# RWKV time mixing with a quantised feed-forward, pipelined over token tiles

A Trainium2 kernel in raw Bass, and a series of changes to it. Each change is traced through the code, then its result is given.

The kernel walks over tiles of 64 tokens of each batch element, and one `tile_step` works on four tiles at once: it mixes the inputs of j = i + 1, projects tile i, solves the recurrence of m = i - 1 and finishes n = i - 2. The tensor engine writes projections to the PSUM banks `fb`, the chunk systems and state steps to `rb`, and the output products to `ob`. The scalar engine copies and applies table functions, the vector engine does sums, transposes and masks, and GPSIMD does the remaining products and powers. Every engine runs its own instruction stream, and explicit semaphores order them; `count(i, per_tile, k)` gives the value to await as `i * per_tile + k`.

## The inputs

The reference program's inputs, by name, type and shape:

~~~text
L0_attn_x: float32 [2, 4096, 512]
L0_attn_time_maa_x: float32 [512]
L0_attn_time_maa: float32 [4, 1, 1, 512]
L0_attn_maa_w1: float32 [128, 512]
L0_attn_maa_w2: float32 [4, 32, 512]
L0_attn_decay_w1: float32 [64, 512]
L0_attn_decay_w2: float32 [64, 512]
L0_attn_aaa_w1: float32 [16, 512]
L0_attn_aaa_w2: float32 [16, 512]
L0_attn_kkk_w1: float32 [16, 512]
L0_attn_kkk_w2: float32 [16, 512]
L0_attn_gate_w1: float32 [128, 512]
L0_attn_gate_w2: float32 [128, 512]
L0_attn_ma_w1: float32 [16, 512]
L0_attn_ma_w2: float32 [16, 512]
L0_attn_mk_w1: float32 [16, 512]
L0_attn_mk_w2: float32 [16, 512]
L0_attn_time_decay: float32 [512]
L0_attn_time_faaaa: float32 [512]
L0_attn_time_aaaaa: float32 [512]
L0_attn_time_misc_a: float32 [512]
L0_attn_time_misc_k: float32 [512]
L0_attn_Wr: float32 [512, 512]
L0_attn_Wk: float32 [512, 512]
L0_attn_Wv: float32 [512, 512]
L0_attn_Wo: float32 [512, 512]
L0_attn_ln_w: float32 [512]
L0_attn_ln_b: float32 [512]
L0_ffn_weight_q: int8 [512, 512]
L0_ffn_weight_scale: float32 [512]
L0_ffn_bias: float32 [512]
~~~

## The kernel

This version passes the check below. Parts that the changes do not touch are left out, as marked.

~~~python
from contextlib import ExitStack
import concourse.bass as bass
from concourse import mybir
F32 = mybir.dt.float32
BF16 = mybir.dt.bfloat16
I32 = mybir.dt.int32
ALU = mybir.AluOpType
ACT = mybir.ActivationFunctionType
AX = mybir.AxisListType
P = 128
HS = 32
CHUNK = 32
HALF = CHUNK // 2
TB = 64
DECAY_SCALE = -0.6065306597126334
LN_EPS = 1e-5
GN_EPS = 64e-5
KK_FLOOR = 1e-24
SIG_FLOOR = 2.0 ** -60
SS_SCALE = 2.0 ** 20
LN_SS_SCALE = 20 * 0.6931471805599453
Q_EPS = 1e-6
ROUND = 1.5 * 2.0 ** 23
ONE_ROW = 96
def count(i, per_tile, k):
    return i * per_tile + k
def rwkv_ffn_kernel(nc, a, out):
    B, T, C = a["x"].shape
    KB = C // P
    QH = P // HS
    NC = TB // CHUNK
    G = KB * B * NC
    GS = KB * B
    TOK = B * TB
    W = KB * TOK
    NT = T // TB
    assert TOK == P and W == 512 and C % P == 0
    with ExitStack() as ctx:
        def sb(name, shape, dt=F32):
            return ctx.enter_context(nc.sbuf_tensor(name, shape, dt))
        def sem(name):
            return ctx.enter_context(nc.semaphore(name))
# ... lines 43 to 51 left out
        DEC, AAA, MA, KKK, MK = range(5)
# ... lines 53 to 77 left out
        XWA, XK, XV, XRG = range(4)
# ... lines 79 to 135 left out
        banks = [ctx.enter_context(nc.psum_tensor(f"bank{n}", [P, 512], F32)) for n in range(8)]
        fb, ob, rb = banks[:3], banks[3], banks[4:]
        MIX_BANK = (2, 0, 2, 2)
# ... lines 139 to 152 left out
        g_rs1, g_xm, g_k2, g_k3, g_k4, g_b0 = (sem(f"g_{n}") for n in "rs1 xm k2 k3 k4 b0".split())
        (p_sb, p_sk, p_p1, p_p2, p_p3, p_t3, p_t, p_rhs, p_u, p_s, p_g) = (
            sem(f"p_{n}") for n in "sb sk p1 p2 p3 t3 t rhs u s g".split())
        (v_pl, v_vraw, v_vsum, v_vT, v_qkT, v_rk, v_blT, v_klT, v_pm, v_mt, v_km, v_e, v_px, v_p1T, v_te1, v_t1, v_p2T, v_t2, v_p3T, v_te, v_t3, v_tx, v_teT, v_t,
         v_rhs, v_snew, v_state, v_rkv) = (
            sem(f"v_{n}") for n in
            "pl vraw vsum vT qkT rk blT klT pm mt km e px p1T te1 t1 p2T t2 p3T te t3 tx teT t rhs snew state rkv".split())
        a_p1, a_p2, a_p3, a_u, a_y, a_g = (sem(f"a_{n}") for n in "p1 p2 p3 u y g".split())
        g_bl, g_kl, g_qk, g_qkf, g_rkv, g_pt, g_ps, g_t0, g_sold = (sem(f"g_{n}") for n in "bl kl qk qkf rkv pt ps t0 sold".split())
        p_o, p_qT, p_ffn = (sem(f"p_{n}") for n in "o qT ffn".split())
        (v_ysqT, v_yvar, v_yrs, v_z1, v_z2, v_yg, v_x2, v_st2, v_x2n, v_qs, v_q1, v_q2, v_ffn) = (
# ... lines 164 to 183 left out
        LIN = 64
        assert R1 <= LIN and LIN + 2 * R2 <= ONE_ROW
        RG = a["maa_w2"].shape[1]
# ... lines 187 to 202 left out
        ALL_LOADED = 16 * (len(plain_loads) + len(padded_loads))
        N_ZEROED = 4
        block = ctx.enter_context(nc.Block())
        GH, SH = G // 2, GS // 2
        U_AT = SH * 3 * CHUNK
        def quad(h):
            return slice(HS * h, HS * h + HS)
        def half(h):
            return slice(GH * h, GH * h + GH)
        def step_half(h):
            return slice(SH * h, SH * h + SH)
        def pairs(bank):
            return bank[:].rearrange("p (g j t) -> p g j t", j=2, t=CHUNK)
        RHS, OUT, NEW = range(3)
        def stacked(bank, matrices):
            return bank[:, 0:GH * matrices * HALF].rearrange("p (g j t) -> p g j t", j=matrices, t=HALF)
        def step_bank(c, h):
            return rb[2 + h] if c == 0 else rb[h]
        def step_part(bank, part):
            return bank[:, 0:U_AT].rearrange("p (g j t) -> p g j t", j=3, t=CHUNK)[:, :, part, :]
        def solutions(bank):
            return bank[:, U_AT:].rearrange("p (g t) -> p g t", t=HS)
        def step(c, h):
            return 2 * c + h + 1
        STEPS = 2 * NC
        @block.sync
        def _(sp):
            def load_x(i):
                sp.wait_ge(v_xn, count(i, 1, 0))
                for b in range(B):
                    sp.dma_start(xin[b * TB:(b + 1) * TB, :], x_tiles[i, b]).then_inc(x_loaded, 16)
# ... lines 234 to 239 left out
            def store(m):
                sp.wait_ge(g_out, count(m, 1, 1))
                for b in range(B):
                    sp.dma_start(out_tiles[m, b], o_sb[b * TB:(b + 1) * TB, :]).then_inc(stored, 16)
# ... lines 244 to 264 left out
        def _(pool):
            steps = [0]
            def then(ins):
                steps[0] += 1
                ins.then_inc(pool_const, 1)
                pool.wait_ge(pool_const, steps[0])
# ... lines 271 to 284 left out
            def keep(t, base, per_row, per_col, compare=ALU.is_ge, fill=0.0):
                then(pool.affine_select(out=t, in_=t, compare_op=compare, fill=fill, base=base,
                                        pattern=[[per_col, t.shape[1]]], channel_multiplier=per_row))
# ... lines 288 to 303 left out
            def mul(out_, in0, in1):
                return nc.gpsimd.tensor_tensor(out_, in0, in1, ALU.mult)
            def add(out_, in0, in1):
                return nc.gpsimd.tensor_tensor(out_, in0, in1, ALU.add)
            def norm_rstd(i):
                pool.wait_ge(v_st1, count(i, 3, 3))
                nc.gpsimd.tensor_tensor(rs1[:, 1:2], rs1[:, 0:1], minus_half[:], ALU.pow).then_inc(g_rs1, 1)
            def mixed_inputs(i, first, last):
                for n in range(first, last + 1):
                    pool.wait_ge(v_xm, count(i, 4, n + 1))
                    add(xm[n][:], xm[n][:], xT[:, :, :, 1:]).then_inc(g_xm, 1)
            def key_gate(i):
                pool.wait_ge(v_k1, count(i, 1, 1))
                nc.gpsimd.tensor_tensor(kmod[:], gma[:], kmod[:], ALU.subtract).then_inc(g_k2, 1)
                pool.wait_ge(g_k2, count(i, 1, 1))
                pool.wait_ge(a_k, count(i, 1, 1))
                mul(kmod[:], kmod[:], kraw[:]).then_inc(g_k3, 1)
# ... lines 321 to 326 left out
            def score_parts(m, h):
# ... lines 328 to 333 left out
                add(pw[:, g, 2, :], pw[:, g, 0, :],
                    ident_half[:].unsqueeze(1).to_broadcast([P, GH, HALF])).then_inc(g_t0, 1)
            def enter(m):
                pool.wait_ge(v_pl, count(m, 1, 1))
# ... lines 338 to 341 left out
            def bonus(m):
                pool.wait_ge(v_q, count(m, 1, 1))
                mul(qk, aq[:, :, 1, :], kt[:]).then_inc(g_qk, 1)
# ... lines 345 to 348 left out
            def bonus_values(m):
                pool.wait_ge(v_rk, count(m, 1, 1))
                mul(qkT[:], vT_raw, rk[:].unsqueeze(2).to_broadcast([P, G, HS])).then_inc(g_rkv, 1)
# ... lines 352 to 356 left out
            def add_bonus(n):
                pool.wait_ge(v_z2, count(n, 1, 1))
                add(yc[:], yc[:], rkv[:]).then_inc(g_z3, 1)
            def norm2_rstd(n):
                pool.wait_ge(v_st2, count(n, 3, 3))
                nc.gpsimd.tensor_tensor(rs2[:, 1:2], rs2[:, 0:1], minus_half[:], ALU.pow).then_inc(g_rs2, 1)
            def residual_bias(n):
                add(x2b[:], xres[:], ffn_bias[:]).then_inc(g_x2b, 1)
# ... lines 365 to 368 left out
            def tile_step(i, mix=True, project=True, solve=True, finish=True):
# ... lines 370 to 390 left out
                if mix:
                    mixed_inputs(j, XWA, XK)
                if finish:
                    norm2_rstd(n)
# ... lines 395 to 416 left out
        def _(act):
            def run(out_, in_, func, **kw):
                return nc.scalar.activation(out_, in_, func, **kw)
# ... lines 420 to 427 left out
            def low_rank(i):
                act.wait_ge(p_lo, count(i, 1, 1))
                run(lo[:], fb[1][:, 0:TOK], ACT.Tanh).then_inc(a_lo, 1)
# ... lines 431 to 435 left out
            def gate_hidden(i):
                act.wait_ge(p_hg, count(i, 1, 1))
                run(hid[2][:], fb[1][:, 0:TOK], ACT.Tanh).then_inc(a_hg, 1)
            def keys(i):
                act.wait_ge(p_k, count(i, 1, 1))
                act.wait_ge(g_k4, count(i, 1, 0))
                run(kraw[:], fb[0][:], ACT.Copy).then_inc(a_k, 1)
# ... lines 443 to 454 left out
            def ma_gate(i):
                act.wait_ge(p_ma, count(i, 1, 1))
                run(gma[:], fb[1][:], ACT.Sigmoid).then_inc(a_ma, 1)
            def mk_gate(i):
                act.wait_ge(p_mk, count(i, 1, 1))
                run(gmk[:], fb[0][:], ACT.Sigmoid).then_inc(a_mk, 1)
            def log_sigmoid(i):
                act.wait_ge(v_sigc, count(i, 1, 1))
                run(lnsig[:], lnsig[:], ACT.Ln).then_inc(a_lnsig, 1)
            def log_squares(i):
                act.wait_ge(v_ss, count(i, 1, 1))
                run(kss[:], kss[:], ACT.Ln, scale=SS_SCALE).then_inc(a_lnss, 1)
# ... lines 467 to 474 left out
            def key_decay(i):
                act.wait_ge(v_wm, count(i, 1, 1))
                run(z[:], z[:], ACT.Exp).then_inc(a_ew, 1)
            def queries(i):
                act.wait_ge(p_r, count(i, 1, 1))
                act.wait_ge(v_q, count(i, 1, 0))
                run(r_raw, fb[1][:].rearrange("p (g t) -> p g t", t=CHUNK), ACT.Copy).then_inc(a_r, 1)
            def values(i):
                act.wait_ge(p_v, count(i, 1, 1))
                act.wait_ge(v_vraw, count(i, 1, 0))
                run(val[:], fb[2][:], ACT.Copy).then_inc(a_v, 1)
            def power(m, h, ready, done):
                act.wait_ge(ready, count(m, 2, h + 1))
                run(pw[:, half(h), 0, :], stacked(rb[h], 3)[:, :, 0, :], ACT.Copy).then_inc(done, 1)
            def power1(m, h):
                act.wait_ge(p_p1, count(m, 2, h + 1))
                act.wait_ge(g_t0, count(m, 2, h + 1))
                run(pw[:, half(h), 0, :], stacked(rb[h], 2)[:, :, 0, :], ACT.Copy).then_inc(a_p1, 1)
            def solution(m, c, h):
                act.wait_ge(p_u, count(m, STEPS, step(c, h)))
                run(u_sb[:, step_half(h)], solutions(step_bank(c, h)), ACT.Copy).then_inc(a_u, 1)
# ... lines 496 to 508 left out
            def log_variance(n):
                act.wait_ge(v_yvar, count(n, 1, 1))
                run(gn_var[:], gn_var[:], ACT.Ln, scale=1.0 / HS, bias=gn_eps[:]).then_inc(a_lnv, 1)
            def inverse_deviation(n):
                act.wait_ge(a_lnv, count(n, 1, 1))
                run(gn_var[:], gn_var[:], ACT.Exp, scale=-0.5).then_inc(a_rstd, 1)
# ... lines 515 to 518 left out
            def tile_step(i, mix=True, project=True, solve=True, finish=True):
# ... lines 520 to 537 left out
                if solve:
                    power(m, 0, p_p2, a_p2)
                    power(m, 1, p_p2, a_p2)
                if project:
                    log_squares(i)
                if solve:
                    power(m, 0, p_p3, a_p3)
                if mix:
                    front_transposed(j)
                if solve:
                    power(m, 1, p_p3, a_p3)
                if finish:
                    inverse_deviation(n)
                if project:
                    queries(i)
                    exponentials(i)
                    key_decay(i)
                    values(i)
                if mix:
                    low_rank(j)
# ... lines 558 to 588 left out
        def _(dve):
            V = nc.vector
            def tt(out_, in0, in1, op):
                return V.tensor_tensor(out_, in0, in1, op)
            def by_chunk(t):
                return t[:].rearrange("p (g t) -> p g t", t=CHUNK)
# ... lines 595 to 625 left out
            def removal_keys(i):
                dve.wait_ge(p_kkk, count(i, 1, 1))
                dve.wait_ge(a_k, count(i, 1, 1))
                tt(kk[:], fb[1][:], kraw[:], ALU.add).then_inc(v_kk, 1)
            def decay_sums(i):
                dve.wait_ge(a_sig, count(i, 1, 1))
                V.tensor_scalar(lnsig[:], sig[:], SIG_FLOOR, None, ALU.max).then_inc(v_sigc, 1)
                V.tensor_tensor_scan(cum[:], chunk_reset[:], sig[:], 0.0, ALU.mult, ALU.add).then_inc(v_cum, 1)
            def key_norm(i):
                dve.wait_ge(a_sq, count(i, 1, 1))
                V.transpose(by_chunk(rn), by_chunk(sq)).then_inc(v_sqT, 1)
                dve.wait_ge(v_sqT, count(i, 1, 1))
                V.tensor_reduce(kss[:], by_chunk(rn), AX.X, ALU.add).then_inc(v_kss, 1)
                dve.wait_ge(v_kss, count(i, 1, 1))
                V.tensor_scalar(kss[:], kss[:], KK_FLOOR, None, ALU.max).then_inc(v_ss, 1)
            def key_gate(i):
                dve.wait_ge(a_ma, count(i, 1, 1))
                dve.wait_ge(g_k4, count(i, 1, 0))
                V.scalar_tensor_tensor(kmod[:], gma[:], -1.0, ga[:], ALU.add, ALU.mult).then_inc(v_k1, 1)
            def key_decay(i):
                dve.wait_ge(a_lnsig, count(i, 1, 1))
                tt(z[:], z[:], lnsig[:], ALU.min).then_inc(v_w, 1)
                dve.wait_ge(v_w, count(i, 1, 1))
                dve.wait_ge(a_mk, count(i, 1, 1))
                V.scalar_tensor_tensor(z[:], z[:], -0.5, gmk[:], ALU.add, ALU.mult).then_inc(v_wm, 1)
# ... lines 651 to 664 left out
                dve.wait_ge(a_p, count(i, 1, 1))
                dve.wait_ge(p_rhs, count(i, STEPS, 0))
                tt(aq[:, :, 0, :], by_chunk(kk), pdec[:, :, 0:CHUNK], ALU.mult).then_inc(v_a, 1)
                dve.wait_ge(a_r, count(i, 1, 1))
                tt(aq[:, :, 1, :], r_raw, pdec[:, :, 1:], ALU.mult).then_inc(v_q, 1)
            def enter(m):
                dve.wait_ge(a_p, count(m, 1, 1))
                V.tensor_copy(plast[:].unsqueeze(2), pdec[:, :, CHUNK:]).then_inc(v_pl, 1)
            def token_major_values(m):
                dve.wait_ge(a_v, count(m, 1, 1))
                V.transpose(vT_raw, by_chunk(val)).then_inc(v_vraw, 1)
                dve.wait_ge(v_vraw, count(m, 1, 1))
                V.tensor_reduce(v_sum[:], vT_raw, AX.X, ALU.add).then_inc(v_vsum, 1)
                dve.wait_ge(v_vsum, count(m, 1, 1))
                V.scalar_tensor_tensor(vT[:], v_sum[:].unsqueeze(2).to_broadcast([P, G, HS]), -1.0 / HS, vT_raw,
                                       ALU.mult, ALU.add).then_inc(v_vT, 1)
            def token_major_keys(m):
                dve.wait_ge(g_kl, count(m, 1, 1))
                V.transpose(km[:, :, 2, :], kl).then_inc(v_klT, 1)
                dve.wait_ge(g_bl, count(m, 1, 1))
                V.transpose(pm[:, :, 2, :], bl).then_inc(v_blT, 1)
            def masked(out_, bank, mask):
                return tt(out_.rearrange("p g j t -> p g (j t)"),
                          bank[:].rearrange("p (g j) -> p g j", j=2 * CHUNK),
                          mask[:].rearrange("p j t -> p (j t)").unsqueeze(1).to_broadcast([P, GH, 2 * CHUNK]),
                          ALU.mult)
            def scores_b(m, h):
                dve.wait_ge(p_sb, count(m, 2, h + 1))
                V.transpose(mt[:, half(h)], pairs(rb[h])[:, :, 0, :]).then_inc(v_mt, 1)
                tt(pw[:, half(h), 1, :], pairs(rb[h])[:, :, 0, HALF:],
                   mask_half[:, 0:HALF].unsqueeze(1).to_broadcast([P, GH, HALF]), ALU.mult).then_inc(v_e, 1)
                masked(pm[:, half(h), 0:2, :], rb[h], mask_b).then_inc(v_pm, 1)
            def scores_k(m, h):
                dve.wait_ge(p_sk, count(m, 2, h + 1))
                masked(km[:, half(h), 0:2, :], rb[2 + h], mask_k).then_inc(v_km, 1)
            def spread(out_, stacked_):
                return tt(out_.rearrange("p g (a t) -> p g a t", a=2),
                          stacked_.unsqueeze(2).to_broadcast([P, GH, 2, HALF]),
                          mask_half[:].rearrange("p (a t) -> p a t", a=2).unsqueeze(1).to_broadcast(
                              [P, GH, 2, HALF]), ALU.mult)
            POWER1, POWER2, POWER3 = range(3)
            def transpose_power(m, h, k, ready, done):
                dve.wait_ge(ready, count(m, 2, h + 1))
                spread(px[:, half(h)], pw[:, half(h), 0, :]).then_inc(v_px, 1)
                dve.wait_ge(v_px, count(m, 6, 2 * k + h + 1))
                V.transpose(pt[:, half(h)], px[:, half(h)]).then_inc(done, 1)
            def first_power(m, h):
                transpose_power(m, h, POWER1, a_p1, v_p1T)
                tt(pw[:, half(h), 1, :], stacked(rb[h], 2)[:, :, 1, :], pw[:, half(h), 1, :],
                   ALU.add).then_inc(v_te1, 1)
            def next_power(m, h, k, copied, transposed, sums):
                transpose_power(m, h, k, copied, transposed)
                tt(pw[:, half(h), 1:3, :], stacked(rb[h], 3)[:, :, 1:3, :], pw[:, half(h), 1:3, :],
                   ALU.add).then_inc(sums, 1)
            def half_inverse(m, h):
                dve.wait_ge(p_t3, count(m, 2, h + 1))
                tt(te[:, half(h), HALF:], stacked(rb[h], 2)[:, :, 0, :], pw[:, half(h), 1, :], ALU.add).then_inc(v_te, 1)
                tt(pw[:, half(h), 2, :], stacked(rb[h], 2)[:, :, 1, :], pw[:, half(h), 2, :], ALU.add).then_inc(v_t3, 1)
                dve.wait_ge(v_te, count(m, 2, h + 1))
                V.transpose(pt[:, half(h)], te[:, half(h)]).then_inc(v_teT, 1)
                dve.wait_ge(v_t3, count(m, 2, h + 1))
                spread(tx[:, half(h)], pw[:, half(h), 2, :]).then_inc(v_tx, 1)
            def inverse(m, h):
                dve.wait_ge(p_t, count(m, 2, h + 1))
                dve.wait_ge(v_tx, count(m, 2, h + 1))
                tt(tx[:, half(h), HALF:], stacked(rb[h], 1)[:, :, 0, :], tx[:, half(h), HALF:], ALU.add).then_inc(v_t, 1)
            def right_hand_sides(m, c, h):
                dve.wait_ge(p_rhs, count(m, STEPS, step(c, h)))
                V.transpose(rhs_sb[:, step_half(h)], step_part(step_bank(c, h), RHS)).then_inc(v_rhs, 1)
            def update_state(m, c, h):
                s = step_half(h)
                dve.wait_ge(p_s, count(m, STEPS, step(c, h)))
                V.transpose(s_new[:, s], step_part(step_bank(c, h), NEW)).then_inc(v_snew, 1)
                dve.wait_ge(v_snew, count(m, STEPS, step(c, h)))
                dve.wait_ge(g_sold, count(m, STEPS, step(c, h)))
                tt(state[(c + 1) % 2][:, s], s_new[:, s], s_old[:, s], ALU.add).then_inc(v_state, 1)
            def bonus_sums(m):
                dve.wait_ge(g_qkf, count(m, 1, 1))
                V.tensor_reduce(rk[:], qkT[:], AX.X, ALU.add).then_inc(v_rk, 1)
            def bonus_rows(m):
                dve.wait_ge(g_qk, count(m, 1, 1))
                V.transpose(qkT[:], qk).then_inc(v_qkT, 1)
            def bonus(m):
                dve.wait_ge(g_rkv, count(m, 1, 1))
                dve.wait_ge(g_z3, count(m, 1, 0))
                V.transpose(by_chunk(rkv), qkT[:]).then_inc(v_rkv, 1)
            def head_variance(n):
                dve.wait_ge(a_ysq, count(n, 1, 1))
                V.transpose(by_chunk(gn_rstd), by_chunk(ysq)).then_inc(v_ysqT, 1)
                dve.wait_ge(v_ysqT, count(n, 1, 1))
                V.tensor_reduce(gn_var[:], by_chunk(gn_rstd), AX.X, ALU.add).then_inc(v_yvar, 1)
            def head_norm(n):
                dve.wait_ge(a_rstd, count(n, 1, 1))
                V.transpose(by_chunk(gn_rstd), gn_var[:].unsqueeze(2).to_broadcast([P, G, CHUNK])).then_inc(v_yrs, 1)
                dve.wait_ge(v_yrs, count(n, 1, 1))
                tt(yc[:], y_sb[:], gn_rstd[:], ALU.mult).then_inc(v_z1, 1)
                dve.wait_ge(v_z1, count(n, 1, 1))
                for k in range(KB):
                    c = slice(k * TOK, (k + 1) * TOK)
                    ins = V.tensor_scalar(yc[:, c], yc[:, c], ln_w[:, k:k + 1], ln_b[:, k:k + 1], ALU.mult,
                                          ALU.add)
                ins.then_inc(v_z2, 1)
# ... lines 767 to 778 left out
                V.bn_aggr(mv2[:], bn2[:]).then_inc(v_st2, 1)
                dve.wait_ge(v_st2, count(n, 3, 2))
                V.tensor_scalar(rs2[:, 0:1], mv2[:, 1:2], LN_EPS, None, ALU.add).then_inc(v_st2, 1)
            def quantiser(n):
                dve.wait_ge(g_rs2, count(n, 1, 1))
                V.tensor_scalar(x2n[:], xres[:], mv2[:, 0:1], rs2[:, 1:2], ALU.subtract, ALU.mult).then_inc(v_x2n, 1)
                dve.wait_ge(v_x2n, count(n, 1, 1))
                V.tensor_reduce(qs[:, 0:1], x2n[:], AX.X, ALU.max, apply_absolute_value=True).then_inc(v_qs, 1)
                dve.wait_ge(v_qs, count(n, 3, 1))
                V.tensor_scalar(qs[:, 1:2], qs[:, 0:1], Q_EPS, 1.0 / 127.0, ALU.max, ALU.mult).then_inc(v_qs, 1)
                dve.wait_ge(v_qs, count(n, 3, 2))
                V.reciprocal(qs[:, 2:3], qs[:, 1:2]).then_inc(v_qs, 1)
            def quantised_rows(n):
                dve.wait_ge(v_qs, count(n, 3, 3))
                V.tensor_scalar(x2n[:], x2n[:], qs[:, 2:3], ROUND, ALU.mult, ALU.add).then_inc(v_q1, 1)
                dve.wait_ge(v_q1, count(n, 1, 1))
                V.tensor_scalar(q_bf[:], x2n[:], ROUND, 127.0, ALU.subtract, ALU.min).then_inc(v_q2, 1)
            def feed_forward(n):
                dve.wait_ge(p_ffn, count(n, 1, 1))
                V.scalar_tensor_tensor(o_sb[:], ob[:], qs[:, 1:2], ffn_scale[:], ALU.mult,
                                       ALU.mult).then_inc(v_ffn, 1)
            def tile_step(i, mix=True, project=True, solve=True, finish=True):
                j, m, n = i + 1, i - 1, i - 2
                if solve:
                    enter(m)
                if mix:
                    norm_input(j)
                if finish:
                    head_variance(n)
                if solve:
                    token_major_values(m)
                    scores_b(m, 0)
                if project:
                    removal_keys(i)
                if solve:
                    scores_b(m, 1)
                if mix:
                    normalised(j)
                if solve:
                    scores_k(m, 0)
                    scores_k(m, 1)
                if project:
                    decay_sums(i)
                if solve:
                    bonus_rows(m)
                    first_power(m, 0)
                if project:
                    key_norm(i)
                if solve:
                    first_power(m, 1)
                if project:
                    key_gate(i)
                if solve:
                    token_major_keys(m)
                    next_power(m, 0, POWER2, a_p2, v_p2T, v_t1)
                    next_power(m, 1, POWER2, a_p2, v_p2T, v_t1)
                    next_power(m, 0, POWER3, a_p3, v_p3T, v_t2)
                    next_power(m, 1, POWER3, a_p3, v_p3T, v_t2)
                if project:
                    key_decay(i)
                if mix:
                    shift_mix(j)
                if solve:
                    bonus_sums(m)
                    half_inverse(m, 0)
                    half_inverse(m, 1)
                if finish:
                    head_norm(n)
                if project:
                    removal_directions(i)
                if finish:
                    gate_heads(n)
                if mix:
                    mixed_inputs(j, XWA, XWA)
                if solve:
                    inverse(m, 0)
                    inverse(m, 1)
                    right_hand_sides(m, 0, 0)
                    bonus(m)
                    right_hand_sides(m, 0, 1)
                if mix:
                    mixed_inputs(j, XK, XK)
                if project:
                    undecayed(i)
                if finish:
                    residual(n)
                if mix:
                    mixed_inputs(j, XV, XV)
                if solve:
                    update_state(m, 0, 0)
                    update_state(m, 0, 1)
                if finish:
                    quantiser(n)
                if solve:
                    right_hand_sides(m, 1, 0)
                    right_hand_sides(m, 1, 1)
                if finish:
                    quantised_rows(n)
                if mix:
                    mixed_inputs(j, XRG, XRG)
                if project:
                    decayed(i)
                if solve:
                    for h in range(2):
                        update_state(m, 1, h)
# ... lines 884 to 900 left out
        def _(pe):
# ... lines 902 to 913 left out
            def systems(groups):
                return [(n, g, quad(h)) for n, g in groups for h in range(QH)]
            def half_systems(h):
                return systems([(n, GH * h + n) for n in range(GH)])
            def part_of(all_systems, part):
                size = len(all_systems) // 2
                return all_systems[part * size:(part + 1) * size]
            def step_systems(c, h):
                return systems([(j, (SH * h + j) * NC + c) for j in range(SH)])
            def hold():
                pe.sem_inc(pe_turns, 1)
# ... lines 925 to 930 left out
            def low_rank(i):
                pe.wait_ge(v_mix, count(i, 1, 1))
                pe.wait_ge(a_r, count(i, 1, 0))
                full(fb[1], w_maa1, mix, [0]).then_inc(p_lo, 1)
            def mixed_input(i, n, blocks):
                if blocks[0] == 0:
                    if n == XWA:
                        pe.wait_ge(a_lo, count(i, 1, 1))
                        pe.wait_ge(a_v, count(i, 1, 0))
                    if n == XV:
                        pe.wait_ge(v_xm, count(i, 4, XWA + 1))
                    if n == XRG:
                        pe.wait_ge(v_xm, count(i, 4, XV + 1))
                ins = second(fb[MIX_BANK[n]], w_maa2[:, (1, 2, 3, 0)[n], :], lo, blocks)
                if blocks[-1] == KB - 1:
                    ins.then_inc(p_xm, 1)
            def hidden(i, n):
                x, w = ((xm[XWA], w_hwa), (xm[XK], w_hk))[n]
                pe.wait_ge(g_xm, count(i, 4, n + 1))
                if n == 1:
                    pe.wait_ge(a_hg, count(i, 1, 0))
                full(fb[n], w, x, [0]).then_inc(p_hid, 1)
            def keys(i, blocks):
                if blocks[0] == 0:
                    pe.wait_ge(a_hid, count(i, 2, 1))
                    pe.wait_ge(g_xm, count(i, 4, XK + 1))
                ins = full(fb[0], w_k, xm[XK], blocks)
                if blocks[-1] == KB - 1:
                    ins.then_inc(p_k, 1)
# ... lines 960 to 995 left out
                    ins.then_inc(p_r, 1)
            def gate_hidden(i):
                pe.wait_ge(a_r, count(i, 1, 1))
                full(fb[1], w_gate1, xm[XRG], [0]).then_inc(p_hg, 1)
            def values(i, blocks):
                if blocks[0] == 0:
                    pe.wait_ge(g_xm, count(i, 4, XV + 1))
                    pe.wait_ge(a_sig, count(i, 1, 1))
                ins = full(fb[2], w_v, xm[XV], blocks)
                if blocks[-1] == KB - 1:
                    ins.then_inc(p_v, 1)
            def output_gate(m, blocks):
                if blocks[0] == 0:
                    pe.wait_ge(a_hg, count(m, 1, 1))
                ins = second(fb[0], w_gate2, hid[2], blocks)
                if blocks[-1] == KB - 1:
                    ins.then_inc(p_g, 1)
            def scores(bank, h, part, keys_):
                for n, g, q in part_of(half_systems(h), part):
                    ins = mm(bank[q, 64 * n:64 * n + 64], keys_[q, g, :],
                             aq[q, g].rearrange("p j t -> p (j t)"), start=True, stop=True)
                return ins
            def scores_b(m, h, part):
                if h == 0 and part == 0:
                    pe.wait_ge(v_q, count(m, 1, 1))
                    pe.wait_ge(a_y, count(m, STEPS, 0))
                    hold()
                ins = scores(rb[h], h, part, bt)
                if part == 1:
                    ins.then_inc(p_sb, 1)
            def scores_k(m, h, part):
                if h == 0 and part == 0:
                    pe.wait_ge(v_k, count(m, 1, 1))
                    hold()
                ins = scores(rb[2 + h], h, part, kt)
                if part == 1:
                    ins.then_inc(p_sk, 1)
            def power1(m, h, part):
                if part == 0:
                    pe.wait_ge(g_pt, count(m, 2, h + 1))
                    pe.wait_ge(g_ps, count(m, 2, h + 1))
                    hold()
                for n, g, q in part_of(half_systems(h), part):
                    ins = mm(rb[h][q, CHUNK * n:CHUNK * (n + 1)], pt[q, g, :],
                             pw[q, g, 0:2].rearrange("p j t -> p (j t)"), start=True, stop=True)
                if part == 1:
                    ins.then_inc(p_p1, 1)
            def square_and_apply(m, h, part, transposed, sums, done):
                if part == 0:
                    pe.wait_ge(transposed, count(m, 2, h + 1))
                    pe.wait_ge(sums, count(m, 2, h + 1))
                    hold()
                for n, g, q in part_of(half_systems(h), part):
                    ins = mm(rb[h][q, 3 * HALF * n:3 * HALF * (n + 1)], pt[q, g, :],
                             pw[q, g].rearrange("p j t -> p (j t)"), start=True, stop=True)
                if part == 1:
                    ins.then_inc(done, 1)
            def power2(m, h, part):
                if part == 0:
                    pe.wait_ge(g_t0, count(m, 2, h + 1))
                square_and_apply(m, h, part, v_p1T, v_te1, p_p2)
            def power3(m, h, part):
                square_and_apply(m, h, part, v_p2T, v_t1, p_p3)
            def half_inverse(m, h, part):
                if part == 0:
                    pe.wait_ge(v_p3T, count(m, 2, h + 1))
                    pe.wait_ge(v_t2, count(m, 2, h + 1))
                    hold()
                for n, g, q in part_of(half_systems(h), part):
                    ins = mm(rb[h][q, CHUNK * n:CHUNK * (n + 1)], pt[q, g, :],
                             pw[q, g, 1:3].rearrange("p j t -> p (j t)"), start=True, stop=True)
                if part == 1:
                    ins.then_inc(p_t3, 1)
            def inverse(m, h, part):
                if part == 0:
                    pe.wait_ge(v_teT, count(m, 2, h + 1))
                    pe.wait_ge(v_t3, count(m, 2, h + 1))
                    hold()
                for n, g, q in part_of(half_systems(h), part):
                    ins = mm(rb[h][q, HALF * n:HALF * (n + 1)], pt[q, g, :], pw[q, g, 2, :], start=True, stop=True)
                if part == 1:
                    ins.then_inc(p_t, 1)
            def from_values(m, c, h, part):
                bank = step_bank(c, h)
                if part == 0:
                    if h == 0:
                        pe.wait_ge(v_klT, count(m, 1, 1))
                    pe.wait_ge(v_km, count(m, 2, h + 1))
                    if c == 1:
                        pe.wait_ge(v_t, count(m, 2, h + 1))
                    hold()
                for j, g, q in part_of(step_systems(c, h), part):
                    mm(bank[q, 3 * CHUNK * j:3 * CHUNK * (j + 1)], vT[q, g, :], km[q, g].rearrange("p j t -> p (j t)"),
                       start=(j == 0), stop=False, skip_group_check=True)
            def from_state(m, c, h):
                bank, old = step_bank(c, h), state[c % 2]
                pe.wait_ge(v_state, count(m, STEPS, step(c, h)))
                hold()
                for j, g, q in step_systems(c, h):
                    ins = mm(bank[q, 3 * CHUNK * j:3 * CHUNK * j + 2 * CHUNK], old[q, SH * h + j, :],
                             aq[q, g].rearrange("p j t -> p (j t)"), start=False, stop=False, skip_group_check=True)
                ins.then_inc(p_rhs, 1)
            def solve_step(m, c, h):
                bank = step_bank(c, h)
                pe.wait_ge(v_t, count(m, 2, h + 1))
                pe.wait_ge(v_rhs, count(m, STEPS, step(c, h)))
                hold()
                for j, g, q in step_systems(c, h):
# ... lines 1104 to 1106 left out
            def from_solutions(m, c, h):
# ... lines 1108 to 1116 left out
                ins.then_inc(p_s, 1)
            def project_out(n, blocks):
                if blocks[0] == 0:
                    pe.wait_ge(v_yg, count(n, 1, 1))
                    pe.wait_ge(v_ffn, count(n, 1, 0))
                for k in blocks:
                    ins = mm(ob[:], yc[:, k * TOK:(k + 1) * TOK], w_o[:, k, :], start=(k == 0), stop=(k == KB - 1))
                if blocks[-1] == KB - 1:
                    ins.then_inc(p_o, 1)
# ... lines 1126 to 1136 left out
            def tile_step(i, mix=True, project=True, solve=True, finish=True):
# ... lines 1138 to 1160 left out
                    a_gate(i, [2, 3])
                if solve:
                    scores_k(m, 0, 0)
                if project:
                    ma_gate(i, [0, 1])
                if solve:
                    scores_k(m, 0, 1)
                if project:
                    ma_gate(i, [2, 3])
                    mk_gate(i, [0, 1])
                if solve:
                    scores_k(m, 1, 0)
                if project:
                    mk_gate(i, [2, 3])
                if solve:
                    scores_k(m, 1, 1)
                    power1(m, 0, 0)
                if project:
                    queries(i, [0])
                if solve:
                    power1(m, 0, 1)
                if mix:
                    transposed_input(j)
                if project:
                    queries(i, [1])
                if solve:
                    power1(m, 1, 0)
                    power1(m, 1, 1)
                if project:
                    queries(i, [2])
                if solve:
                    power2(m, 0, 0)
                if project:
                    queries(i, [3])
                if solve:
                    power2(m, 0, 1)
                    power2(m, 1, 0)
                if project:
                    values(i, [0])
                if solve:
                    power2(m, 1, 1)
                if project:
                    values(i, [1])
                if solve:
                    power3(m, 0, 0)
                    power3(m, 0, 1)
                if project:
                    values(i, [2])
                if solve:
                    power3(m, 1, 0)
                if project:
                    values(i, [3])
                if solve:
                    power3(m, 1, 1)
                    half_inverse(m, 0, 0)
                if mix:
                    low_rank(j)
                if solve:
                    half_inverse(m, 0, 1)
                if mix:
                    mixed_input(j, XWA, [0, 1])
                if solve:
                    half_inverse(m, 1, 0)
                    half_inverse(m, 1, 1)
                    from_values(m, 0, 0, 0)
                if mix:
                    mixed_input(j, XWA, [2, 3])
                    mixed_input(j, XK, [0, 1])
                if solve:
                    from_values(m, 0, 0, 1)
                if mix:
                    mixed_input(j, XK, [2, 3])
                if solve:
                    from_values(m, 0, 1, 0)
                    from_values(m, 0, 1, 1)
                    inverse(m, 0, 0)
                if finish:
                    project_out(n, [0])
                if solve:
                    inverse(m, 0, 1)
                if finish:
                    project_out(n, [1])
                if solve:
                    inverse(m, 1, 0)
                    inverse(m, 1, 1)
                if finish:
                    project_out(n, [2])
                if solve:
                    from_state(m, 0, 0)
                if finish:
                    project_out(n, [3])
                if solve:
                    from_state(m, 0, 1)
                    from_values(m, 1, 0, 0)
                if mix:
                    mixed_input(j, XV, [0, 1])
                if solve:
                    from_values(m, 1, 0, 1)
                if mix:
                    mixed_input(j, XV, [2, 3])
                    pe.wait_ge(v_xm, count(j, 4, XK + 1))
                if solve:
                    output_gate(m, [0, 1])
                    solve_step(m, 0, 0)
                    solve_step(m, 0, 1)
                    from_values(m, 1, 1, 0)
                    output_gate(m, [2, 3])
                    from_values(m, 1, 1, 1)
                if project:
                    gate_hidden(i)
                if solve:
                    from_solutions(m, 0, 0)
                    from_solutions(m, 0, 1)
                if mix:
                    mixed_input(j, XRG, [0, 1])
                    mixed_input(j, XRG, [2, 3])
                if solve:
                    pe.wait_ge(a_g, count(m, 1, 1))
                if mix:
                    hidden(j, 0)
                if solve:
                    from_state(m, 1, 0)
                    from_state(m, 1, 1)
                    solve_step(m, 1, 0)
                if finish:
                    quantised(n)
                if mix:
                    hidden(j, 1)
                if solve:
                    solve_step(m, 1, 1)
                    from_solutions(m, 1, 0)
                    from_solutions(m, 1, 1)
                if finish:
                    feed_forward(n)
            pe.wait_ge(loaded, ALL_LOADED)
            pe.wait_ge(const_done, 2)
            tile_step(-1, project=False, solve=False, finish=False)
            tile_step(0, solve=False, finish=False)
            tile_step(1, finish=False)
            with pe.Fori(2, NT - 1) as i:
                tile_step(i)
# ... lines 1302 to 1304 left out
def kernel(**inputs):
# ... lines 1306 to 1308 left out
    def turned(v):
        return np.ascontiguousarray(np.asarray(v).T)
    def by_channel(v):
        v = np.asarray(v)
        v = v.reshape(*v.shape[:-1], v.shape[-1] // P, P)
        return np.ascontiguousarray(np.moveaxis(v, -1, 0))
# ... lines 1315 to 1329 left out
    for n, v in laid.items():
        arrays[f"in_{n}"] = v
        args[n] = nc.dram_tensor(f"in_{n}", v.shape, mybir.dt.from_np(v.dtype), kind="ExternalInput").ap()
    out = nc.dram_tensor("out", laid["x"].shape, F32, kind="ExternalOutput").ap()
# ... lines 1334 to 1337 left out
~~~

## The check

Each version is built for the chip and then run in the instruction-level simulator with its race detector on. The run must end, and the outputs must be finite and agree with the reference within bounds. A version can fail by a data race (a PSUM bank conflict among them), a semaphore race, a deadlock, NaN or inf, wrong values, a read of memory that it has not written, or a refusal by the build. The simulator fills memory that was never written with NaN and refuses most reads of bytes that still belong to an earlier tile.

## Change 1, to the kernel above

~~~diff
--- before.py
+++ after.py
@@ -709,13 +709,15 @@
                 dve.wait_ge(v_px, count(m, 6, 2 * k + h + 1))
                 V.transpose(pt[:, half(h)], px[:, half(h)]).then_inc(done, 1)
             def first_power(m, h):
-                transpose_power(m, h, POWER1, a_p1, v_p1T)
+                dve.wait_ge(p_p1, count(m, 2, h + 1))
                 tt(pw[:, half(h), 1, :], stacked(rb[h], 2)[:, :, 1, :], pw[:, half(h), 1, :],
                    ALU.add).then_inc(v_te1, 1)
-            def next_power(m, h, k, copied, transposed, sums):
-                transpose_power(m, h, k, copied, transposed)
+                transpose_power(m, h, POWER1, a_p1, v_p1T)
+            def next_power(m, h, k, product, copied, sums, done):
+                dve.wait_ge(product, count(m, 2, h + 1))
                 tt(pw[:, half(h), 1:3, :], stacked(rb[h], 3)[:, :, 1:3, :], pw[:, half(h), 1:3, :],
                    ALU.add).then_inc(sums, 1)
+                transpose_power(m, h, k, copied, done)
             def half_inverse(m, h):
                 dve.wait_ge(p_t3, count(m, 2, h + 1))
                 tt(te[:, half(h), HALF:], stacked(rb[h], 2)[:, :, 0, :], pw[:, half(h), 1, :], ALU.add).then_inc(v_te, 1)
@@ -823,6 +825,7 @@
                     bonus_rows(m)
                     first_power(m, 0)
                 if project:
+                    decay_sums(i)
                     key_norm(i)
                 if solve:
                     first_power(m, 1)
@@ -830,10 +833,10 @@
                     key_gate(i)
                 if solve:
                     token_major_keys(m)
-                    next_power(m, 0, POWER2, a_p2, v_p2T, v_t1)
-                    next_power(m, 1, POWER2, a_p2, v_p2T, v_t1)
-                    next_power(m, 0, POWER3, a_p3, v_p3T, v_t2)
-                    next_power(m, 1, POWER3, a_p3, v_p3T, v_t2)
+                    next_power(m, 0, POWER2, p_p2, a_p2, v_t1, v_p2T)
+                    next_power(m, 1, POWER2, p_p2, a_p2, v_t1, v_p2T)
+                    next_power(m, 0, POWER3, p_p3, a_p3, v_t2, v_p3T)
+                    next_power(m, 1, POWER3, p_p3, a_p3, v_t2, v_p3T)
                 if project:
                     key_decay(i)
                 if mix:
@@ -1040,10 +1043,10 @@
                              pw[q, g, 0:2].rearrange("p j t -> p (j t)"), start=True, stop=True)
                 if part == 1:
                     ins.then_inc(p_p1, 1)
-            def square_and_apply(m, h, part, transposed, sums, done):
+            def square_and_apply(m, h, part, transposed, inverse_so_far, done):
                 if part == 0:
                     pe.wait_ge(transposed, count(m, 2, h + 1))
-                    pe.wait_ge(sums, count(m, 2, h + 1))
+                    pe.wait_ge(inverse_so_far, count(m, 2, h + 1))
                     hold()
                 for n, g, q in part_of(half_systems(h), part):
                     ins = mm(rb[h][q, 3 * HALF * n:3 * HALF * (n + 1)], pt[q, g, :],
@@ -1051,9 +1054,7 @@
                 if part == 1:
                     ins.then_inc(done, 1)
             def power2(m, h, part):
-                if part == 0:
-                    pe.wait_ge(g_t0, count(m, 2, h + 1))
-                square_and_apply(m, h, part, v_p1T, v_te1, p_p2)
+                square_and_apply(m, h, part, v_p1T, g_t0, p_p2)
             def power3(m, h, part):
                 square_and_apply(m, h, part, v_p2T, v_t1, p_p3)
             def half_inverse(m, h, part):
~~~

The change puts the sums of `first_power` and `next_power` ahead of their transposes, drops `power2`'s wait on `v_te1`, and adds a call of `decay_sums(i)` before `key_norm(i)`. Two things are to be checked: whether `power2` reads `pw` only after the sum counted by `v_te1` has landed, and whether every write of `lnsig` and increment of `v_sigc` matches what `log_sigmoid` and `key_decay` expect.

In `first_power` the sum into `pw[:, half(h), 1, :]` is issued ahead of the `spread` and of the `V.transpose` that raises `v_p1T`. The vector queue is a strict FIFO, and the transpose waits on `v_px`, which the `spread` behind the sum raises. `v_p1T` therefore covers the sum, and `power2` reads it finished.

`decay_sums(i)` now runs twice per tile. Both calls wait only on `a_sig` at `count(i, 1, 1)`, and both write `lnsig`. With `solve=False` only the scan lies between these two writes, and no wait covers the first write: the two writes of `lnsig` race. A chip is harmed too, since the first `v_sigc` frees `log_sigmoid`, and the second write can replace the logarithm that `key_decay` reads. `v_sigc` gains 2 per tile against 1 awaited.

The moved sum no longer waits on `a_p1`, so it can read `rb[h]` together with the scalar engine's `power1`, a collision by the Trainium skill's "PSUM — Partial Sum Buffer". A tile without `solve` has no `first_power` and meets `lnsig` first.

Verdict: it fails with a data race.

Result: the version failed with a data race.

~~~text
RaceCondition: Single-core race (core 0)
WRITE(lnsig) without proper synchronization with prior op WRITE(lnsig) which is DVE instruction #36, but this WRITE is only synchronized with DVE instructions through #34.
Prior Instruction I-1084 : DVE TensorScalarPtr wait:S[a_sig]>=1 out=[dt.float32@lnsig_set:[[512, 128], [1, 512]]] in=[dt.float32@sig_set:[[512, 128], [1, 512]], 0.0000000000000000008673617379884035] op0=AluOpType.max reverse0=False op1=AluOpType.bypass reverse1=False apply_transpose=False is_tensor_scalar_addr=False is_scalar_tensor_tensor=False is_tensor_tensor_scan=False negate_second_output=False  update:S[v_sigc]++1
[cut]
~~~

## Change 2, to the kernel above

~~~diff
--- before.py
+++ after.py
@@ -1205,21 +1205,18 @@
                     power3(m, 0, 0)
                     power3(m, 0, 1)
                 if project:
+                    values(i, [1])
                     values(i, [2])
                 if solve:
                     power3(m, 1, 0)
-                if project:
-                    values(i, [3])
-                if solve:
                     power3(m, 1, 1)
                     half_inverse(m, 0, 0)
+                if project:
+                    values(i, [3])
                 if mix:
                     low_rank(j)
                 if solve:
                     half_inverse(m, 0, 1)
-                if mix:
-                    mixed_input(j, XWA, [0, 1])
-                if solve:
                     half_inverse(m, 1, 0)
                     half_inverse(m, 1, 1)
                     from_values(m, 0, 0, 0)
~~~

The change issues `values(i, [1])` also before `values(i, [2])`, moves `values(i, [3])` behind `half_inverse(m, 0, 0)`, and takes out the call `mixed_input(j, XWA, [0, 1])` there. Two things are to be checked: whether `fb[2]` holds each value block complete when `p_v` is raised, and whether all four XWA blocks are written to `fb[2]` after the waits on `a_lo` and `a_v`.

`values` raises `p_v` only where `blocks[-1] == KB - 1`, and `KB` is 4, so only the call with `[3]` raises it. Blocks 0, 1, 1 and 2 stand ahead of that call, and matmuls complete in program order. `p_v` still follows all four blocks, once per tile.

`mixed_input` awaits `a_lo` and `a_v` only under `if blocks[0] == 0`. For `XWA` that was the call with `[0, 1]`; the remaining `[2, 3]` awaits nothing. In `tile_step(-1, project=False, solve=False, finish=False)` it directly follows `low_rank(j)`. The last matmul of `low_rank` raises `p_lo`, and the scalar engine then writes `lo` by `ACT.Tanh`. `p_lo` covers tensor work only up to that matmul, while the `XWA` matmuls behind it read `lo`. Nothing orders that read against the write of `lo`: a data race.

Blocks 0 and 1 of `XWA` also never reach `fb[2]`, though `p_xm` is raised. That shows only to a later reader of `p_xm`; the race on `lo` stands right behind the first `p_lo`.

Verdict: it fails with a data race.

Result: the version failed with a data race.

~~~text
RaceCondition: Single-core race (core 0)
WRITE(lo) without proper synchronization with prior op READ(lo) which is PE instruction #10, but this WRITE is only synchronized with PE instructions through #8.
Prior Instruction I-2013 :  PE Matmult out=[dt.float32@bank2_set+384:[[512, 128], [1, 128]]] in=[dt.float32@lo_set:[[128, 128], [1, 128]], dt.float32@w_maa2_set+896:[[2048, 128], [1, 128]]] start_tensor_calc=True stop_tensor_calc=True tile_size=(128, 128) tile_position=(0, 0)  update:S[p_xm]++1
Current Instruction I-605 : ACT Activation wait:S[p_lo]>=1 out=[dt.float32@lo_set:[[128, 128], [1, 128]]] in=[dt.float32@bank1_set:[[512, 128], [1, 128]], 0, 1, 0] func=ActivationFunctionType.Tanh  update:S[a_lo]++1
~~~

## Change 3, to the kernel above

~~~diff
--- before.py
+++ after.py
@@ -1238,20 +1238,17 @@
                     project_out(n, [0])
                 if solve:
                     inverse(m, 0, 1)
-                if finish:
-                    project_out(n, [1])
-                if solve:
                     inverse(m, 1, 0)
                     inverse(m, 1, 1)
                 if finish:
+                    project_out(n, [1])
                     project_out(n, [2])
                 if solve:
                     from_state(m, 0, 0)
-                if finish:
-                    project_out(n, [3])
-                if solve:
                     from_state(m, 0, 1)
                     from_values(m, 1, 0, 0)
+                if finish:
+                    project_out(n, [3])
                 if mix:
                     mixed_input(j, XV, [0, 1])
                 if solve:
~~~

The change issues `project_out(n, [1])` after both `inverse(m, 1, ...)` parts and `project_out(n, [3])` after `from_values(m, 1, 0, 0)`. Two things are to be checked: whether the accumulation in `ob` runs from its first to its last block with no other write to that bank between, and whether no wait ahead of the later `p_o` increment depends on work that itself follows `p_o`.

`project_out` writes `ob`, which is `banks[3]`, with `start=(k == 0)` and `stop=(k == KB - 1)`. Between its blocks now stand `inverse` on `rb[0]` and `rb[1]`, `from_state(m, 0, h)` on `rb[2]` and `rb[3]`, and `from_values(m, 1, 0, 0)` on `rb[0]`. `rb` is `banks[4:]`, and a `start` clears written-bits only in its own bank. The blocks stay in the order 0 to 3, so the sum in `ob` is whole.

The calls with `[1]` and `[3]` hold no wait. Newly ahead of `p_o` are the waits of `from_state(m, 0, 1)` and `from_values(m, 1, 0, 0)`. The latter's `v_klT` and `v_km` counts were already awaited by `from_values(m, 0, 0, 0)`. Its `v_t` at 2m + 1 comes from the vector engine's `inverse(m, 0)`, issued ahead of `residual(n)` and needing `p_t` from earlier matmuls. `v_state` at 4m + 2 cannot need `update_state(m, ...)`, whose `p_s` is raised later in both orders; earlier increments supply it. Nothing in this list needs this tile's `p_o`, so no circle closes.

Verdict: it passes the check.

Result: the version passed the check.

## Change 4, to the kernel above

~~~diff
--- before.py
+++ after.py
@@ -1224,16 +1224,16 @@
                     half_inverse(m, 1, 1)
                     from_values(m, 0, 0, 0)
                 if mix:
+                    mixed_input(j, XWA, [0, 1])
                     mixed_input(j, XWA, [2, 3])
                     mixed_input(j, XK, [0, 1])
                 if solve:
                     from_values(m, 0, 0, 1)
-                if mix:
-                    mixed_input(j, XK, [2, 3])
-                if solve:
                     from_values(m, 0, 1, 0)
                     from_values(m, 0, 1, 1)
                     inverse(m, 0, 0)
+                if mix:
+                    mixed_input(j, XK, [2, 3])
                 if finish:
                     project_out(n, [0])
                 if solve:
~~~

The change adds a call `mixed_input(j, XWA, [0, 1])` just before `mixed_input(j, XWA, [2, 3])` and moves `mixed_input(j, XK, [2, 3])` behind `inverse(m, 0, 0)`. Two things are to be checked: whether `fb[2]` holds each XWA block exactly once summed when `p_xm` is raised, and whether nothing the tensor engine awaits before the XK increment of `p_xm` depends on that increment.

`mixed_input(j, XWA, [0, 1])` is issued twice, each time awaiting `a_lo` at j + 1 and `a_v` at j; the second time both are already met. Before the first call `fb[2]` held the values of tile i, so in the passing kernel that call replaces its columns rather than adding to them. The same code with the same `lo` and weights replaces them again with the same numbers. `p_xm` rises only for `blocks[-1] == KB - 1`, that is for `[2, 3]`: once, behind every block, since matmuls complete in order.

`XK` goes to `MIX_BANK[1]`, bank `fb[0]`. Between its halves only `rb[2]`, `rb[3]` and `rb[0]` are written. Newly ahead of its `p_xm` stand `from_values(m, 0, 1, 0)`, which awaits `v_km` at 2m + 2, and `inverse(m, 0, 0)`, which awaits `v_teT` and `v_t3` at 2m + 1. The vector engine raises these in `scores_k(m, 1)` and `half_inverse(m, 0)`, both issued ahead of `mixed_inputs(j, XWA, XWA)` and so ahead of `mixed_inputs(j, XK, XK)`. Its queue is in order, so none of them depends on the later `XK` increment.

Verdict: it passes the check.

Result: the version passed the check.
